# A change to a kernel

A Trainium2 kernel in raw Bass. Each change is traced through the code before it is run; then its result is given, and at the end why.

## The inputs

From the reference program:

~~~python
kernel_name = 'mk_dlrm_tower_d1_rec_r8_e8f7d6'
~~~

The reference program's inputs, by name, type and shape:

~~~text
dense_ctx: float32 [2048, 16]
ids: int32 [2048, 26]
tbl_0: float32 [1250, 32]
tbl_1: float32 [125000, 32]
tbl_2: float32 [1000, 32]
tbl_3: float32 [1250, 32]
tbl_4: float32 [1250, 32]
tbl_5: float32 [12500, 32]
tbl_6: float32 [12500, 32]
tbl_7: float32 [1250, 32]
tbl_8: float32 [125000, 32]
tbl_9: float32 [1250, 32]
tbl_10: float32 [1000, 32]
tbl_11: float32 [1250, 32]
tbl_12: float32 [12500, 32]
tbl_13: float32 [125000, 32]
tbl_14: float32 [1250, 32]
tbl_15: float32 [12500, 32]
tbl_16: float32 [1250, 32]
tbl_17: float32 [1250, 32]
tbl_18: float32 [125000, 32]
tbl_19: float32 [125000, 32]
tbl_20: float32 [1250, 32]
tbl_21: float32 [12500, 32]
tbl_22: float32 [12500, 32]
tbl_23: float32 [1250, 32]
tbl_24: float32 [1250, 32]
tbl_25: float32 [1250, 32]
W_top1: float32 [272, 512]
b_top1: float32 [512]
W_top2: float32 [512, 256]
b_top2: float32 [256]
W_top3: float32 [256, 1]
L0_rec_W1: float32 [128, 26, 26]
L0_rec_b1: float32 [128]
L0_rec_W2: float32 [128, 128, 26]
L0_rec_b2: float32 [128]
~~~

## The kernel

This version passes the check below. Parts that the changes do not touch are left out, as marked.

~~~python
from contextlib import ExitStack
import concourse.bass as bass
from concourse import mybir
P = 128
BATCH, FIELDS, DIM = 2048, 26, 32
TILES = BATCH // P
QUADS = P // DIM
DENSE, HID1, HID2 = 16, 512, 256
M1, M2 = HID1 // P, HID2 // P
HOT = [20, 23, 24, 25, 2, 10]
ORDER = [f for f in range(FIELDS) if f not in HOT] + HOT
HOTS = len(HOT)
COLD = FIELDS - HOTS
HOT_P, HOT_CHUNKS = 125, 10
HOT_CHUNKS_OF = [10, 10, 10, 10, 8, 8]
# ... lines 16 to 21 stand in the diff
K0, L0, U0, V0 = 0, 4, 8, 9
GROUP_OF = [(K0, L0), (L0, U0), (U0, V0), (V0, HALF)]
BLOCK = 32
WITHIN = sum((b - a) * (b - a + 1) // 2 for a, b in GROUP_OF)
KL, KLU = (L0 - K0) * (U0 - L0), U0 - K0
KEPT = KL + KLU
ACROSS = HALF * (HALF + 1) // 2 - WITHIN
ONE_AT, X_AT = WITHIN, BLOCK
NONE_AT = BLOCK + ACROSS
E_AT = 3 * BLOCK
ROWS = [E_AT + HALF, E_AT]
BASE = [0, ROWS[0]]
PAIRS = ROWS[0] + ROWS[1]
COLS = FIELDS + 1
# ... lines 36 to 38 left out
OWN_SLOTS = 3
# ... lines 40 to 44 left out
N_PIECES = 2 * HALF + OWN_SLOTS
TERMS_W = [(b - a) * (HALF - (b - a)) for a, b in GROUP_OF]
TERMS_X = [(U0 - L0) * (HALF - U0) + HALF - V0, (L0 - K0) * (HALF - U0) + HALF - V0, KLU * (HALF - V0), 0]
TERMS = [w + x for w, x in zip(TERMS_W, TERMS_X)]
SPEC = [TERMS[0], TERMS[1], TERMS[2] + KEPT, TERMS[3] + KEPT]
AT_OWN = E_AT
AT_FH = AT_OWN + WITHIN
COMMON = AT_FH + HALF * HALF
WPACK = [[SPEC[g] + COMMON + SPEC[g + 1] for g in (0, 2)] for n in range(2)]
WPACK_AT = [[0, WPACK[0][0]], [sum(WPACK[0]), sum(WPACK[0]) + WPACK[1][0]]]
WPACK_ALL = sum(WPACK[0]) + sum(WPACK[1])
HR = DIM // 2
GR = 8
GROUPS = DIM // GR
GPH = GROUPS // 2
# ... lines 60 to 64 left out
RING = 5
YS = 4
CROSS = [(0, (L0, U0), (K0, L0)), (KL, (U0, V0), (K0, U0)), (KEPT, (V0, HALF), (K0, V0))]
def group(q):
    return [g for g, (a, b) in enumerate(GROUP_OF) if a <= q < b][0]
def bank_columns(n, g):
    return (SPEC[g], 0) if g % 2 == 0 else (0, COMMON)
# ... lines 72 to 80 left out
def wait(engine, sem, count):
    if count > 0:
        engine.wait_ge(sem, count)
def build(nc, ap, tables, out):
    f32, bf16, f16, i32 = mybir.dt.float32, mybir.dt.bfloat16, mybir.dt.float16, mybir.dt.int32
    ALU, ACT = mybir.AluOpType, mybir.ActivationFunctionType
    ctx = ExitStack()
    with ctx:
        def sb(name, shape, dt=f32):
            return ctx.enter_context(nc.sbuf_tensor(name, shape, dt))
        def pb(name, shape):
            return ctx.enter_context(nc.psum_tensor(name, shape, f32))
        def sem(name):
            return ctx.enter_context(nc.semaphore(name))
        idx_all = sb("idx_all", [P, TILES, FIELDS], i32)
        gathered = sb("gathered", [P, RING, FIELDS * DIM])
        et = [sb(f"et{p}", [P, DIM, COLS]) for p in range(2)]
        bd = [sb(f"bd{p}", [P, DIM, QUADS, COLS]) for p in range(2)]
        prod = [sb(f"prod{h}", [P, HR, PAIRS]) for h in range(2)]
        tt = [sb(f"tt{p}", [P, NSLOT, P]) for p in range(2)]
        cw = sb("cw", [P, N_PIECES, P])
        wz1 = sb("wz1", [P, 3, P])
        late = sb("late", [P, 2 * HID1 + M1 * HID2 + M1 * P + M2 * P + 2 * P + 2 * P])
        wt1 = late[:, 0:2 * HID1].rearrange("p (k m) -> p k m", k=2)
        at = 2 * HID1
# ... lines 106 to 114 left out
        y = sb("y", [1, YS, P])
        dense_t = sb("dense_t", [STACK_ROWS, BATCH], bf16)
        wt1d = sb("wt1d", [STACK_ROWS, HID1], bf16)
        small = sb("small", [P, M1 + 2 * M2 + 1])
        bt1, bt2 = small[:, 0:M1], small[:, M1:M1 + M2]
        wt3, b2c = small[:, M1 + M2:M1 + 2 * M2], small[:, M1 + 2 * M2:]
        b2k = sb("b2k", [P, 1])
        ident = sb("ident", [P, P])
        hot_table = sb("hot_table", [HOT_P, HOTS, HOT_CHUNKS, PARTS, DIM], bf16)
        one_hot = sb("one_hot", [P, HOT_CHUNKS, HOTS, P], bf16)
        row_i = sb("row_i", [HOT_P, HOT_CHUNKS], i32)
# ... lines 126 to 132 stand in the diff
        cb_own_blocks = cb_own[:, :, :, :].rearrange("p n (i s) c -> p s (n i) c", s=OWN_SLOTS)
        w2t = bd[1][:, :, :, :].rearrange("p r q s -> p (r q s)")[:, 0:P * FIELDS].rearrange("p (d h) -> p d h", h=P)
        wpack_all = gathered[:, 2:5, :].rearrange("p b f -> p (b f)")[:, 0:WPACK_ALL]
        wpack = [[wpack_all[:, WPACK_AT[n][i]:WPACK_AT[n][i] + WPACK[n][i]] for i in range(2)] for n in range(2)]
# ... lines 137 to 143 stand in the diff
        at += TILES * DENSE
        dense_part = [tt0_mem[:, at:at + TILES * DENSE].bitcast(bf16)[:, i * TILES * DENSE:(i + 1) * TILES * DENSE]
                      .rearrange("p (t f) -> p t f", f=DENSE) for i in range(2)]
# ... lines 147 to 153 stand in the diff
        fold_mem = tt[1][:, :, :].rearrange("p s b -> p (s b)")
        fold_half = fold_mem[:, 0:2 * H3].rearrange("p (n x y d) -> p n x y d", n=2, x=HALF, y=HALF)
        fold_kl = cw[:, :, :].rearrange("p s h -> p (s h)")[:, 0:2 * U0 * STRIPE].rearrange(
# ... lines 157 to 163 left out
        ids_d = nc.dram_tensor("hot_ids_16", (TILES, HOTS * P), f16, kind="Internal").ap()
        ps_t = [pb(f"ps_t{n}", [P, 1024]) for n in range(2)]
        ps_z = pb("ps_z", [P, 512])
        ps_1 = pb("ps_1", [P, 512])
        ps_e = pb("ps_e", [P, 512])
        ps_s = pb("ps_s", [P, 512])
        z1_ps, z2_ps = ps_z[:, 0:P], ps_z[:, P:2 * P]
        ps_2 = ps_1[:, 0:M2 * P]
        y_ps = ps_1[0:1, M2 * P:(M2 + 1) * P]
        e_ps = ps_e[:, 0:HR * COLS].rearrange("p (r s) -> p r s", s=COLS)
        last1_ps = [ps_t[m // 2][:, (m % 2) * 512:(m % 2) * 512 + P] for m in range(M1)]
# ... lines 175 to 194 stand in the diff
        s_fold = sem("s_fold")
        s_own_turned = sem("s_own_turned")
        s_cw_ps, s_cw_ev = sem("s_cw_ps"), sem("s_cw_ev")
        s_hot_parts = sem("s_hot_parts")
        s_wparts = sem("s_wparts")
        s_b2 = sem("s_b2")
        ids_ready = [sem(f"ids_ready{p}") for p in range(2)]
        gather_done = [[sem(f"gather_done{b}{n}") for n in range(2)] for b in range(RING)]
        et_done = sem("et_done")
        one_hot_ready = sem("one_hot_ready")
# ... lines 205 to 221 left out
        DENSE_TURNS = [range(t, t + 4) for t in range(0, TILES, 4)]
        pieces = [(cb_all[:, n, d, :], (S_0 + 1, S_1)[n] + d) for n in range(2) for d in range(HALF)]
        pieces += [(cb_own_turned[:, i * P:(i + 1) * P], S_OWN + i) for i in range(OWN_SLOTS)]
        CW_TURNS = [range(c, min(c + 4, N_PIECES)) for c in range(0, N_PIECES, 4)]
        LAST = TILES - 1
        def hot_count(t):
            return t - FIRST_HOT + 1
        def gathers_of(t, n):
# ... lines 230 to 235 stand in the diff
            sp.dma_start(idx_all[:, :, :], ap["idx"]).then_inc(s_idx, 16)
            sp.dma_start(ids_i[:, :], ap["hot_ids"]).then_inc(s_ids, 16)
            sp.dma_start(wpack_all, ap["wa"]).then_inc(s_pack, 16)
# ... lines 239 to 255 stand in the diff
                wait(sp, z_done, t - 1)
                places = [gx[p], tt[p][:, SLOT_ONE[1], :], tt[p][:, SLOT_ONE[0], :]]
                for i, place in enumerate(places):
                    row, end = GX_FIRST[i], GX_FIRST[i] + GX[i]
                    while row < end:
                        d, a = row // HALF, row % HALF
                        count, at = min(HALF - a, end - row), GX_AT[i] + row - GX_FIRST[i]
                        sp.dma_start(place[at:at + count, :],
                                     tt[p][E_AT + a:E_AT + a + count, S_E + d, :]).then_inc(gx_ready[p], 16)
                        row += count
# ... lines 266 to 281 stand in the diff
            for t in range(TILES - 3, TILES):
                store_y(t)
            for i in range(YS):
                sp.wait_ge(s_out[i], 16 * (TILES // YS))
        @block.gpsimd
        def _(pool):
# ... lines 288 to 291 left out
            nc.gpsimd.iota(row_i[:, :], pattern=[[HOT_P, HOT_CHUNKS]], base=0, channel_multiplier=1
                           ).then_inc(s_rows, 1)
            pool.wait_ge(s_idx, 16)
            for t in range(TILES):
# ... lines 296 to 301 stand in the diff
                        out=gathered[:, b, f * DIM:(f + 1) * DIM], out_offset=None, in_=tables[f],
                        in_offset=bass.IndirectOffsetOnAxis(ap=idx_all[:, t, f:f + 1], axis=0),
                    ).then_inc(gather_done[b][f // HALF], 16)
        @block.vector
        def _(dve):
            nc.vector.memset(dense_s, 0.0).then_inc(s_parts, 1)
            for p in range(2):
                last = nc.vector.memset(et[p][:, :, C_ONE:C_ONE + 1], 1.0)
# ... lines 310 to 315 stand in the diff
            for row, part, _ in STACK:
                if part == 0:
                    nc.vector.tensor_copy(dense_s[:, :, row:row + DENSE], dense_part[0])
            nc.vector.tensor_tensor(dense_n, dense_n, dense_part[0], ALU.subtract).then_inc(s_parts, 1)
# ... lines 320 to 322 left out
            for row, part, _ in STACK:
                if part == 1:
# ... lines 325 to 364 stand in the diff
                    if count:
                        o = cb_all[:, :, :, row:row + count]
                        if second:
                            term = fold_half[:, :, q, p0:q, :].rearrange("p n y d -> p n d y")
# ... lines 369 to 374 stand in the diff
                            "p d (y x) -> p d y x", x=p1 - p0)
                        if second:
                            term = fold_half[:, n, q0:q1, p0:p1, :].rearrange("p x y d -> p d x y")
                        else:
                            term = fold_half[:, n, p0:p1, q0:q1, :].rearrange("p x y d -> p d y x")
                        last = nc.vector.tensor_tensor(o, o, term, ALU.add)
                last.then_inc(s_fold, 1)
            def fold_kept(second):
                for q in range(HALF):
                    row, p0 = within_row(q)
                    g, count = group(q), q - p0 + 1 - second
# ... lines 386 to 389 left out
                    if second:
# ... lines 391 to 393 left out
                    for d0, d1, place in others(g):
                        o = cb_all[:, :, d0:d1, AT_OWN + row:AT_OWN + row + count]
                        nc.vector.tensor_tensor(o, o, term[:, :, place:place + d1 - d0, :], ALU.add)
                xs, ys = (GROUP_OF[1], GROUP_OF[0]) if second else (GROUP_OF[0], GROUP_OF[1])
                at = TERMS_W[int(second)]
                for n in range(2):
                    term = fold_own(*xs, at, at + (ys[1] - ys[0]) * (HALF - U0))[:, n, :, :].rearrange(
                        "p x (y d) -> p x y d", d=HALF - U0).rearrange(
                            "p x y d -> p d x y" if second else "p x y d -> p d y x")
                    o = cb_own[:, n, OWN_FIRST:, 0:KL].rearrange("p d (y x) -> p d y x", x=L0 - K0)
                    nc.vector.tensor_tensor(o, o, term, ALU.add)
                if second:
# ... lines 406 to 409 left out
                last = nc.vector.tensor_tensor(o, o, term, ALU.add)
                last.then_inc(s_fold, 1)
            def one_hots(t):
                dve.wait_ge(ids_ready[t % 2], 16 * (t // 2 + 1))
# ... lines 414 to 420 stand in the diff
                dve.wait_ge(rows_picked[i], hot_count(t))
                fields = ROUNDS[i]
                nf = len(fields)
                f0 = (COLD + fields[0]) * DIM
                nc.vector.tensor_reduce(gathered[:, t % RING, f0:f0 + nf * DIM].rearrange("p (f k) -> p f k", k=DIM),
                                        ps_s[:, 0:nf * PARTS * DIM].rearrange("s (f i d) -> s f d i", i=PARTS, d=DIM),
                                        axis=mybir.AxisListType.X, op=ALU.add).then_inc(rows_placed[i], 1)
            def transposed(t, n):
                p, b = t % 2, t % RING
                wait(dve, bd_ready, t - 1)
                if n == 1:
                    for i in range(2):
                        dve.wait_ge(rows_placed[i], hot_count(t))
                dve.wait_ge(gather_done[b][n], 16 * gathers_of(t, n))
                nc.vector.transpose(
                    et[p][:, :, AT_HALF[n]:AT_HALF[n] + HALF].rearrange("p r f -> p f r"),
# ... lines 437 to 443 stand in the diff
                dve.wait_ge(et_done, 2 * t + n + 1)
                if n == 0:
                    wait(dve, e_read, 2 * t + h)
                else:
                    wait(dve, prod_ready[1 - h], t + h)
                nc.vector.tensor_copy(e_ps[:, :, f0:f0 + HALF], e[:, :, f0:f0 + HALF]).then_inc(e_mirrored, 1)
                if n == 0:
                    wait(dve, t_done[1], GROUPS * (t - 1) + GPH * (h + 1))
                    nc.vector.tensor_copy(prod[h][:, :, E_AT:E_AT + HALF], e[:, :, 0:HALF])
                dve.wait_ge(e_mirrored, mirrored_by(t, h, n))
                def within(q):
                    row, p0 = within_row(q)
                    at, count = BASE[n] + row, q - p0 + 1
                    return nc.vector.tensor_tensor(
                        prod[h][:, :, at:at + count], e[:, :, f0 + p0:f0 + q + 1],
                        e_ps[:, :, f0 + q:f0 + q + 1].broadcast_to([P, HR, count]), ALU.mult)
                def across(row, q0, q1, p0, p1):
                    at, ny, nx = BASE[n] + X_AT + row, q1 - q0, p1 - p0
                    nc.vector.tensor_tensor(
                        prod[h][:, :, at:at + ny * nx].rearrange("p r (y x) -> p r y x", x=nx),
                        e[:, :, f0 + p0:f0 + p1].unsqueeze(2).broadcast_to([P, HR, ny, nx]),
                        e_ps[:, :, f0 + q0:f0 + q1].unsqueeze(3).broadcast_to([P, HR, ny, nx]), ALU.mult)
                for row, (q0, q1), (p0, p1) in CROSS:
                    across(row, q0, q1, p0, p1)
                for q in range(HALF):
                    last = within(q)
                if n == 0:
# ... lines 471 to 508 stand in the diff
                        transposed(s + 1, n)
                if s + 2 < TILES:
                    one_hots(s + 2)
                if s + 1 < TILES:
                    for n in range(2):
                        products(s + 1, 0, n)
# ... lines 515 to 528 stand in the diff
                     dense_bank[i][0:STACK_ROWS, 0:len(ts) * P]).then_inc(s_dn_ev, 1)
            act.wait_ge(s_own0, 1)
# ... lines 531 to 537 stand in the diff
                     bank[:, common + AT_FH:common + COMMON])
                if g >= 2:
                    kept = KL if g == 2 else KEPT
                    at = spec + TERMS[g]
# ... lines 542 to 558 stand in the diff
            def triples_out(t, g, n):
                p = t % 2
                if g == 0 and n == 0:
                    wait(act, z_done, t - 1)
                act.wait_ge(t_done[n], GROUPS * t + g + 1)
                samples = slice(g * GR, (g + 1) * GR)
                c, own = n * C_B, 2 * (1 - n) * BLOCK
                parts = [(0, E_AT, 0, (S_0, S_1)[n], (C_ONE, 0)[n], HALF + 1),
                         (0, BLOCK, E_AT, (S_1, S_0 + 1)[n], c, HALF),
                         (X_AT, BLOCK, own, S_OWN, c + U0 - OWN_FIRST, OWN_SLOTS),
                         (X_AT, BLOCK, own + BLOCK, S_OWN, c + U0 - OWN_FIRST + OWN_SLOTS, OWN_SLOTS)]
                if n == 0:
                    parts.append((E_AT, HALF, E_AT, S_E, C_B, HALF))
                for row, rows, at, s0, c0, count in parts:
                    last = copy(
                        tt[p][at:at + rows, s0:s0 + count, :].rearrange("p s (q r) -> p s q r", q=QUADS)[:, :, :, samples],
                        ps_t[n][row:row + rows, :].rearrange("p (r w) -> p r w", w=RW)[:, :, 0:QUADS * COLS].rearrange(
                            "p r (q s) -> p s q r", q=QUADS)[:, c0:c0 + count, :, :])
                last.then_inc(t_copied[n], 1)
            def z_out(t):
                act.wait_ge(z_done, t + 1)
                wait(act, top1_done, t)
                copy(z[:, 0, :], z1_ps)
                if t == 0:
                    act.wait_ge(s_b2, 1)
                nc.scalar.activation(z[:, 1, :], z2_ps, ACT.Identity, bias=b2k[:, 0:1]).then_inc(z_ready, 1)
            def h1_out(t):
                act.wait_ge(top1_done, t + 1)
                wait(act, top2_done, t)
                if t == 0:
                    act.wait_ge(s_wparts, 5)
                for m in range(M1):
                    last = nc.scalar.activation(h1[:, m, :], ps_1[:, m * P:(m + 1) * P], ACT.Relu,
                                                bias=bt1[:, m:m + 1])
                last.then_inc(h1_ready, 1)
            def h2_out(t):
                act.wait_ge(top2_done, t + 1)
                wait(act, y_done, t)
# ... lines 597 to 600 left out
            def y_out(t):
                act.wait_ge(y_done, t + 1)
                wait(act, s_out[t % YS], 16 * (t // YS))
                copy(y[:, t % YS, :], last_y_ps if t == LAST else y_ps).then_inc(y_ready, 1)
            for q in range(QUADS):
# ... lines 606 to 609 left out
            for q in range(QUADS):
                diagonal(1, q)
            for g in range(GPH):
# ... lines 613 to 617 left out
            for i, turn_pieces in enumerate(CW_TURNS):
                act.wait_ge(s_cw_ps, i + 1)
                bank = cw_bank[i % 2]
# ... lines 621 to 626 stand in the diff
                for n in range(2):
                    triples_out(1, g, n)
            for q in range(QUADS):
                diagonal(2, q)
            for s in range(2, TILES):
# ... lines 632 to 666 left out
        def _(pe):
            pe.wait_ge(s_ident, 1)
            pe.wait_ge(s_parts, 5)
            for i, ts in enumerate(DENSE_TURNS):
                for j, t in enumerate(ts):
# ... lines 672 to 690 stand in the diff
                    if h == 0:
                        pe.wait_ge(bd_ready, t + 1)
                    pe.wait_ge(prod_ready[h], t + 1)
                wait(pe, t_copied[n], GROUPS * t + g)
                for j in range(GR):
                    r = g * GR + j
                    last = nc.tensor.matmul(
                        ps_t[n][0:ROWS[n], j * RW:j * RW + QUADS * COLS],
                        prod[h][:, r - h * HR, BASE[n]:BASE[n] + ROWS[n]],
                        bd[p][:, r, :, :].rearrange("p q s -> p (q s)"), start=True, stop=True)
                last.then_inc(t_done[n], 1)
            def pick_rows(t, i):
                pe.wait_ge(one_hot_ready, hot_count(t))
                wait(pe, rows_placed[1 - i], hot_count(t) - (1 - i))
                for jj, j in enumerate(ROUNDS[i]):
                    chunks = HOT_CHUNKS_OF[j]
                    for c in range(chunks):
                        last = nc.tensor.matmul(ps_s[:, jj * PARTS * DIM:(jj + 1) * PARTS * DIM],
                                                one_hot[0:HOT_P, c, j, :],
                                                hot_table[:, j, c, :, :].rearrange("p i d -> p (i d)"),
                                                start=(c == 0), stop=(c == chunks - 1))
                last.then_inc(rows_picked[i], 1)
            def z2_part(t, lo, hi):
                p = t % 2
                if lo == 0:
                    for n in range(2):
                        pe.wait_ge(t_copied[n], GROUPS * (t + 1))
                    wait(pe, z_ready, t)
                for i in range(lo, hi):
                    nc.tensor.matmul(z2_ps, cw[:, i, :], tt[p][:, pieces[i][1], :],
                                     start=(i == 0), stop=(i == N_PIECES - 1))
            def z1_part(t):
                p = t % 2
                if t == 0:
                    pe.wait_ge(s_wz_added, 1)
                pe.wait_ge(gx_ready[p], MOVED * (t // 2 + 1))
                nc.tensor.matmul(z1_ps, wz1[:, 2, :], gx[p][:, :], start=True, stop=False)
                for n in range(2):
                    last = nc.tensor.matmul(z1_ps, wz1[0:Z1_ROWS[n], n, :], tt[p][0:Z1_ROWS[n], SLOT_ONE[n], :],
                                            start=False, stop=(n == 1))
                last.then_inc(z_done, 1)
            def top1(t):
                if t == 0:
                    pe.wait_ge(s_wparts, 5)
                    pe.wait_ge(s_top, 16 * 2)
                pe.wait_ge(z_ready, t + 1)
                wait(pe, y_ready, t)
                for m in range(M1):
                    cols = slice(m * P, (m + 1) * P)
                    nc.tensor.matmul(ps_1[:, cols], wt1d[:, cols], dense_t[:, t * P:(t + 1) * P],
                                     start=True, stop=False)
                    nc.tensor.matmul(ps_1[:, cols], wt1[:, 0, cols], z[:, 0, :], start=False, stop=False)
                    last = nc.tensor.matmul(ps_1[:, cols], wt1[:, 1, cols], z[:, 1, :], start=False, stop=True)
                last.then_inc(top1_done, 1)
            def top2(t):
                pe.wait_ge(h1_ready, t + 1)
                wait(pe, h2_ready, t)
                wait(pe, y_ready, t)
# ... lines 749 to 753 left out
            def top3(t):
                pe.wait_ge(h2_ready, t + 1)
# ... lines 756 to 769 stand in the diff
                for n in range(2):
                    triples(1, g, n)
            pe.wait_ge(s_fold, 4)
            for i, turn_pieces in enumerate(CW_TURNS):
                if turn_pieces[-1] >= 2 * HALF:
                    pe.wait_ge(s_own_turned, 1)
                wait(pe, s_cw_ev, i - 1)
                bank = cw_bank[i % 2]
                for j, c in enumerate(turn_pieces):
                    last = nc.tensor.transpose(bank[:, j * P:(j + 1) * P], pieces[c][0], ident[:, :])
                last.then_inc(s_cw_ps, 1)
# ... lines 781 to 793 stand in the diff
                triples(s, 0, 0)
                if hot:
                    pick_rows(s + 1, 0)
                triples(s, 0, 1)
                top1(s - 2)
                z2_part(s - 1, 0, 4)
                triples(s, 1, 0)
                if hot:
                    pick_rows(s + 1, 1)
                z2_part(s - 1, 4, 10)
                triples(s, 1, 1)
                z2_part(s - 1, 10, 15)
                triples(s, 2, 0)
                top2(s - 2)
                triples(s, 2, 1)
                z2_part(s - 1, 15, 22)
                top3(s - 2)
                triples(s, 3, 0)
                triples(s, 3, 1)
                z2_part(s - 1, 22, N_PIECES)
                z1_part(s - 1)
            z2_part(LAST, 0, 4)
            top1(LAST - 1)
            z2_part(LAST, 4, 14)
            top2(LAST - 1)
            z2_part(LAST, 14, 22)
            top3(LAST - 1)
            z2_part(LAST, 22, N_PIECES)
# ... lines 822 to 825 left out
            pe.wait_ge(z_ready, TILES)
# ... lines 827 to 841 left out
            for i in range(2):
                pe.wait_ge(rows_placed[i], hot_count(LAST))
# ... lines 844 to 849 left out
def packed_terms():
# ... lines 851 to 873 left out
    for n in range(2):
        own, other = (slice(m * HALF, (m + 1) * HALF) for m in (n, 1 - n))
        f0 = n * HALF
        def terms(w, at, ys, ds, width=None, place=0):
            (y0, y1), (d0, d1) = ys, ds
            width = width or d1 - d0
# ... lines 880 to 882 left out
        for g, (a, b) in enumerate(GROUP_OF):
# ... lines 884 to 892 left out
            if g >= 2:
                x = BASE[n] + X_AT
                w[at:at + KEPT] = w1z[x:x + KEPT]
        for i in range(2):
            w = packs[n][i][SPEC[2 * i]:SPEC[2 * i] + COMMON]
            w[AT_OWN:AT_FH] = w1z[BASE[n]:BASE[n] + WITHIN]
            w[AT_FH:COMMON] = w1q[own, other].reshape(-1)
            w[0:E_AT] = w1p[BASE[1 - n]:BASE[1 - n] + E_AT]
    return np.concatenate([packs[n][i] for n in range(2) for i in range(2)]), z_rows
def laid_out(inputs):
    import numpy as np
    order = np.array(ORDER)
    terms, z_rows = packed_terms()
    w1 = inputs["L0_rec_W1"][:, order][:, :, order]
    rest = [inputs["L0_rec_b1"][:, None], np.zeros((P, 1), np.float32)]
    once = np.concatenate([w1.reshape(P, FIELDS * FIELDS), *rest], axis=1)
    turned = np.concatenate([w1.transpose(0, 2, 1).reshape(P, FIELDS * FIELDS), *rest], axis=1)
    def second(codes):
        single = (codes >= ONE) | (codes % (FIELDS + 1) == 0)
        return np.where(single, ZERO, codes)
    ids = inputs["ids"].reshape(TILES, P, FIELDS)
    arrays = {
        "idx": ids[:, :, order].transpose(1, 0, 2),
        "hot_ids": ids[:, :, HOT].transpose(0, 2, 1).reshape(TILES, HOTS * P),
        "dense": inputs["dense_ctx"].reshape(TILES, P, DENSE).transpose(1, 0, 2),
        "wa": once[:, terms], "wb": turned[:, second(terms)],
        "za": once[:, z_rows].transpose(2, 1, 0), "zb": turned[:, second(z_rows)].transpose(2, 1, 0),
        "w2t": inputs["L0_rec_W2"][:, :, order].transpose(1, 2, 0),
# ... lines 921 to 931 stand in the diff
    arrays["wd"] = wd
    arrays["small"] = np.concatenate([inputs["b_top1"].reshape(M1, P).T, inputs["b_top2"].reshape(M2, P).T,
                                      inputs["W_top3"].reshape(M2, P).T, inputs["L0_rec_b2"][:, None]], axis=1)
    arrays.update({t: inputs[t] for t in TABLES})
    return {name: np.ascontiguousarray(a) for name, a in arrays.items()}
def kernel(**inputs):
    import numpy as np
# ... lines 939 to 942 left out
    arrays, ap = {}, {}
    for name, a in laid_out({k: np.asarray(v) for k, v in inputs.items()}).items():
        arrays[f"in_{name}"] = a
        ap[name] = nc.dram_tensor(f"in_{name}", a.shape, mybir.dt.from_np(a.dtype), kind="ExternalInput").ap()
    out = nc.dram_tensor("out", (BATCH, 1), mybir.dt.float32, kind="ExternalOutput").ap()
    build(nc, ap, [ap[t] for t in TABLES], out)
    result = run_bass_kernel_spmd(nc, [arrays], core_ids=[0])
    return result.results[0]["out"]
~~~

## The check

Each version is built for the chip and then run in the instruction-level simulator with its race detector on. The run must end, and the outputs must be finite and agree with the reference within bounds. A version can fail by a data race, a semaphore race, a deadlock, NaN or inf, wrong values, a read of memory that it has not written, or a refusal by the build. The simulator fills memory that was never written with NaN and refuses most reads of bytes that still belong to an earlier tile. The race detector takes semaphore waits and drains, with what follows from them, as order. Queue order serves between TensorE's matmuls and transposes, except in the row-tile case below; on another engine it does not order a compute instruction's write after an earlier compute instruction's read, whatever the distance. It also counts as data races, when nothing orders them, two engines on one PSUM bank and 32-partition quadrant, reads included; two matmuls from different row tiles of one tiling mode into one bank and quadrant; and two Pool instructions in which different Q7 cores both read or both write the same 16 partitions, the cores being counted from each operand's start partition. A wait on an engine's compute instruction covers its earlier compute instructions. Most reads of SBUF or PSUM bytes last written under another tensor's name are refused, padding included.

## Change 1, to the kernel above

~~~diff
--- before.py
+++ after.py
@@ -16,6 +16,7 @@
 ROUNDS = [range(0, 3), range(3, 6)]
 PARTS = 3
 FIRST_HOT = 0
+PICKS_AT = [17, 21]
 STACK = [(0, 0, 0), (DENSE, 1, 0), (2 * DENSE, 2, 0), (64, 0, 1), (64 + DENSE, 1, 1), (96, 0, 2)]
 STACK_ROWS = 96 + DENSE
 HALF = FIELDS // 2
@@ -126,7 +127,7 @@
         row_no = sb("row_no", [HOT_P, HOT_CHUNKS])
         ids_i = sb("ids_i", [TILES, HOTS * P], i32)
         ids_h = sb("ids_h", [TILES, HOTS * P], f16)
-        ids_b = [sb(f"ids_b{p}", [HOT_P, HOTS, P + 2], f16) for p in range(2)]
+        ids_b = [sb(f"ids_b{p}", [P, HOTS, P + 2], f16) for p in range(2)]
         cb_own = sb("cb_own", [P, 2, OWN_BLOCKS, BLOCK])
         uv_mem = sb("uv_mem", [P, 2 * (HALF - U0) * max(TERMS[2:])])
         cb_all = late[:, 0:2 * HALF * P].rearrange("p (n d c) -> p n d c", n=2, d=HALF)
@@ -137,7 +138,7 @@
         tt0_mem = tt[0][:, :, :].rearrange("p s b -> p (s b)")
         wpack_t = tt0_mem[:, 0:WPACK_ALL]
         HOT_F = HOTS * HOT_CHUNKS * DIM
-        hot_n = tt0_mem[0:HOT_P, WPACK_ALL:WPACK_ALL + HOT_F].rearrange("p (j c d) -> p j c d", j=HOTS, d=DIM)
+        hot_n = tt0_mem[:, WPACK_ALL:WPACK_ALL + HOT_F].rearrange("p (j c d) -> p j c d", j=HOTS, d=DIM)
         at = WPACK_ALL + HOT_F
         dense_flat = tt0_mem[:, at:at + TILES * DENSE]
         dense_n = dense_flat.rearrange("p (t f) -> p t f", f=DENSE)
@@ -147,7 +148,7 @@
         at += TILES * DENSE
         wz1_t = tt0_mem[:, at:at + 3 * P].rearrange("p (i h) -> p i h", h=P)
         assert at + 3 * P <= NSLOT * P
-        wd = prod[0][:, :, :].rearrange("p r c -> p (r c)")[0:STACK_ROWS, 0:HID1]
+        wd = gathered[:, 2:5, :].rearrange("p b f -> p (b f)")[0:STACK_ROWS, WPACK_ALL:WPACK_ALL + HID1]
         dense_s = prod[1][:, :, :].rearrange("p r c -> p (r c)")[:, 0:TILES * STACK_ROWS].rearrange(
             "p (t f) -> p t f", f=STACK_ROWS)
         H3, STRIPE, STRIPE_UV = HALF ** 3, max(TERMS), max(TERMS[2:])
@@ -175,20 +176,20 @@
         last2_ps = [ps_1[:, 0:P], ps_e[:, 0:P]]
         last_y_ps = ps_s[0:1, 0:P]
         dense_bank = [ps_z, ps_1, ps_e, ps_s]
-        base_bank = [ps_z[:, :], ps_1[:, :], ps_e[:, :], ps_s[:, :], ps_t[0][:, 0:512], ps_t[0][:, 512:],
-                     ps_t[1][:, 0:512], ps_t[1][:, 512:]]
+        base_bank = [ps_z[:, :], ps_1[:, :], ps_t[0][:, 0:512], ps_t[0][:, 512:], ps_t[1][:, 0:512], ps_t[1][:, 512:]]
         cw_bank = [ps_z, ps_1]
         s_idx, s_pack, s_w2, s_dense = sem("s_idx"), sem("s_pack"), [sem("s_w2a"), sem("s_w2b")], sem("s_dense")
         s_wz, s_hot, s_ids, s_wd, s_top = sem("s_wz"), sem("s_hot"), sem("s_ids"), sem("s_wd"), sem("s_top")
         s_small = sem("s_small")
         s_ident0, s_ident, s_rows = sem("s_ident0"), sem("s_ident"), sem("s_rows")
         s_parts = sem("s_parts")
-        s_ids_d = sem("s_ids_d")
+        s_ids_16, s_ids_d = sem("s_ids_16"), sem("s_ids_d")
+        s_row_no = sem("s_row_no")
         s_packed = sem("s_packed")
         s_wz_added = sem("s_wz_added")
         s_ones = sem("s_ones")
         s_prodc = sem("s_prodc")
-        s_zero = sem("s_zero")
+        s_zero = [sem(f"s_zero{p}") for p in range(2)]
         s_own0 = sem("s_own0")
         s_dn_ps, s_dn_ev = sem("s_dn_ps"), sem("s_dn_ev")
         s_base_ps, s_base_ev = sem("s_base_ps"), sem("s_base_ev")
@@ -230,6 +231,11 @@
             whole = HALF if n == 0 else HALF
             cold = HALF if n == 0 else HALF - HOTS
             return sum(whole if u < FIRST_HOT else cold for u in range(t % RING, t + 1, RING))
+        def spread_ids(queue, t):
+            wait(queue, one_hot_ready, hot_count(t - 2))
+            queue.dma_start(ids_b[t % 2][:, :, 0:P], ids_d[t:t + 1, :].rearrange("a (j s) -> a j s", s=P)
+                            .partition_broadcast(P).rearrange("p a j s -> p (a j) s")
+                            ).then_inc(ids_ready[t % 2], 16)
         block = ctx.enter_context(nc.Block())
         @block.sync
         def _(sp):
@@ -239,17 +245,12 @@
             sp.dma_start(wpack_t, ap["wb"]).then_inc(s_pack, 16)
             w2_half = [slice(i * HALF, (i + 1) * HALF) for i in range(2)]
             sp.dma_start(w2t[:, w2_half[0], :], ap["w2t"][:, w2_half[0], :]).then_inc(s_w2[0], 16)
-            sp.dma_start(wd, ap["wd"]).then_inc(s_wd, 16)
             sp.dma_start(hot_n, ap["hot"]).then_inc(s_hot, 16)
             sp.dma_start(w2t[:, w2_half[1], :], ap["w2t"][:, w2_half[1], :]).then_inc(s_w2[1], 16)
+            sp.dma_start(wd, ap["wd"]).then_inc(s_wd, 16)
             sp.dma_start(wz1[:, :, :], ap["za"]).then_inc(s_wz, 16)
             sp.dma_start(wz1_t, ap["zb"]).then_inc(s_wz, 16)
             sp.dma_start(small[:, :], ap["small"]).then_inc(s_small, 16)
-            def spread_ids(t):
-                wait(sp, one_hot_ready, hot_count(t - 2))
-                sp.dma_start(ids_b[t % 2][:, :, 0:P], ids_d[t:t + 1, :].rearrange("a (j s) -> a j s", s=P)
-                             .partition_broadcast(HOT_P).rearrange("p a j s -> p (a j) s")
-                             ).then_inc(ids_ready[t % 2], 16)
             def move_gx(t):
                 p, k = t % 2, t // 2
                 sp.wait_ge(t_copied[0], GROUPS * (t + 1))
@@ -266,16 +267,14 @@
             def store_y(t):
                 sp.wait_ge(y_ready, t + 1)
                 sp.dma_start(out[t * P:(t + 1) * P, :].rearrange("b a -> a b"), y[:, t % YS, :]).then_inc(s_out[t % YS], 16)
-            sp.wait_ge(s_hot_parts, 1)
-            sp.dma_start(ids_d, ids_h[:, :]).then_inc(s_ids_d, 16)
             sp.wait_ge(s_ids_d, 16)
-            spread_ids(0)
-            spread_ids(1)
-            spread_ids(2)
+            spread_ids(sp, 2)
+            sp.wait_ge(s_base_ps, FIELDS)
+            sp.dma_start(bd[1][:, :, :, :].rearrange("p r q s -> p (r q s)"), ap["zeros"]).then_inc(s_zero[1], 16)
             sp.wait_ge(s_cw_ps, len(CW_TURNS))
             for t in range(TILES):
                 if t + 3 < TILES:
-                    spread_ids(t + 3)
+                    spread_ids(sp, t + 3)
                 move_gx(t)
                 if t >= 3:
                     store_y(t - 3)
@@ -296,6 +295,7 @@
                 b = t % RING
                 if t == 2:
                     pool.wait_ge(s_base_ps, FIELDS)
+                    pool.wait_ge(s_wparts, 5)
                 wait(pool, et_done, 2 * (t - RING + 1))
                 for f in range(FIELDS if t < FIRST_HOT else COLD):
                     pool.indirect_dma_start(
@@ -310,6 +310,10 @@
             last.then_inc(s_ones, 1)
             nc.vector.memset(cb_all[:, :, :, AT_OWN + WITHIN:], 0.0)
             nc.vector.memset(cb_own[:, :, :, :], 0.0).then_inc(s_own0, 1)
+            dve.wait_ge(s_ids, 16)
+            nc.vector.tensor_copy(ids_h[:, :], ids_i[:, :]).then_inc(s_ids_16, 1)
+            dve.wait_ge(s_rows, 1)
+            nc.vector.tensor_copy(row_no[:, :], row_i[:, :]).then_inc(s_row_no, 1)
             dve.wait_ge(s_dense, 16)
             nc.vector.tensor_copy(dense_part[0], dense_n).then_inc(s_parts, 1)
             dve.wait_ge(s_parts, 2)
@@ -325,40 +329,19 @@
                     nc.vector.tensor_copy(dense_s[:, :, row:row + DENSE], dense_part[1])
             nc.vector.tensor_tensor(dense_s[:, :, 2 * DENSE:3 * DENSE], dense_n, dense_part[1], ALU.subtract
                                     ).then_inc(s_parts, 1)
-            dve.wait_ge(s_ids, 16)
-            nc.vector.tensor_copy(ids_h[:, :], ids_i[:, :]).then_inc(s_hot_parts, 1)
-            dve.wait_ge(s_rows, 1)
-            nc.vector.tensor_copy(row_no[:, :], row_i[:, :]).then_inc(s_hot_parts, 1)
             dve.wait_ge(s_pack, 32)
             nc.vector.tensor_tensor(wpack_all, wpack_all, wpack_t, ALU.add).then_inc(s_packed, 1)
-            lower, last_part = slice(64, STACK_ROWS), slice(96, STACK_ROWS)
-            dve.wait_ge(s_wd, 16)
-            nc.vector.tensor_copy(wt1d[0:64, :], wd[0:64])
-            for i, (rows, left) in enumerate(((lower, lower), (lower, last_part))):
-                nc.vector.tensor_copy(wt1d[rows, :], wd[rows]).then_inc(s_wparts, 1)
-                dve.wait_ge(s_wparts, 2 * i + 1)
-                nc.vector.tensor_tensor(wd[left], wd[left], wt1d[left, :], ALU.subtract).then_inc(s_wparts, 1)
-                dve.wait_ge(s_wparts, 2 * i + 2)
-            nc.vector.tensor_copy(wt1d[last_part, :], wd[last_part]).then_inc(s_wparts, 1)
-            dve.wait_ge(s_hot, 16)
-            for i in range(PARTS):
-                nc.vector.tensor_copy(hot_table[:, :, :, i, :], hot_n).then_inc(s_hot_parts, 1)
-                dve.wait_ge(s_hot_parts, 2 * i + 3)
-                if i < PARTS - 1:
-                    nc.vector.tensor_tensor(hot_n, hot_n, hot_table[:, :, :, i, :], ALU.subtract).then_inc(s_hot_parts, 1)
-                    dve.wait_ge(s_hot_parts, 2 * i + 4)
-            HOT_PARTS_DONE = 2 + 2 * PARTS - 1
-            dve.wait_ge(s_wz, 32)
-            nc.vector.tensor_tensor(wz1[:, :, :], wz1[:, :, :], wz1_t, ALU.add).then_inc(s_wz_added, 1)
-            dve.wait_ge(s_dn_ps, len(DENSE_TURNS))
-            dve.wait_ge(s_wparts, 5)
-            for h in range(2):
-                for n in range(2):
-                    at, none = BASE[n] + ONE_AT, BASE[n] + NONE_AT
-                    nc.vector.memset(prod[h][:, :, none:none + E_AT - NONE_AT], 0.0)
-                    last = nc.vector.memset(prod[h][:, :, at:at + 1], 1.0)
-            last.then_inc(s_prodc, 1)
-            def fold(second):
+            def dense_weights():
+                lower, last_part = slice(64, STACK_ROWS), slice(96, STACK_ROWS)
+                dve.wait_ge(s_wd, 16)
+                nc.vector.tensor_copy(wt1d[0:64, :], wd[0:64])
+                for i, (rows, left) in enumerate(((lower, lower), (lower, last_part))):
+                    nc.vector.tensor_copy(wt1d[rows, :], wd[rows]).then_inc(s_wparts, 1)
+                    dve.wait_ge(s_wparts, 2 * i + 1)
+                    nc.vector.tensor_tensor(wd[left], wd[left], wt1d[left, :], ALU.subtract).then_inc(s_wparts, 1)
+                    dve.wait_ge(s_wparts, 2 * i + 2)
+                nc.vector.tensor_copy(wt1d[last_part, :], wd[last_part]).then_inc(s_wparts, 1)
+            def fold_within(second):
                 for q in range(HALF):
                     row, p0 = within_row(q)
                     count = q - p0 + 1 - second
@@ -369,6 +352,7 @@
                         else:
                             term = fold_half[:, :, p0:q + 1, q, :].rearrange("p n x d -> p n d x")
                         nc.vector.tensor_tensor(o, o, term, ALU.add)
+            def fold_across(second):
                 for row, (q0, q1), (p0, p1) in CROSS:
                     for n in range(2):
                         o = cb_all[:, n, :, X_AT + row:X_AT + row + (q1 - q0) * (p1 - p0)].rearrange(
@@ -414,7 +398,7 @@
                 for i in range(2):
                     wait(dve, rows_picked[i], hot_count(t - 1))
                 for c in range(HOT_CHUNKS):
-                    last = nc.vector.tensor_scalar(one_hot[0:HOT_P, c, :, :], ids_b[t % 2][:, :, 0:P],
+                    last = nc.vector.tensor_scalar(one_hot[0:HOT_P, c, :, :], ids_b[t % 2][0:HOT_P, :, 0:P],
                                                    row_no[:, c:c + 1], None, ALU.is_equal)
                 last.then_inc(one_hot_ready, 1)
             def place_rows(t, i):
@@ -437,7 +421,7 @@
                     gathered[:, b, n * HALF * DIM:(n + 1) * HALF * DIM].rearrange("p (f k) -> p f k", k=DIM)
                 ).then_inc(et_done, 1)
             def mirrored_by(t, h, n):
-                return t * 4 + (n * 2 + h if t == 0 else h * 2 + n) + 1
+                return 4 * t + 2 * h + n + 1
             def products(t, h, n):
                 e = et[t % 2][:, h * HR:(h + 1) * HR, :]
                 f0 = AT_HALF[n]
@@ -471,38 +455,69 @@
                     last.then_inc(e_read, 1)
                 if n == 1:
                     last.then_inc(prod_ready[h], 1)
+            dve.wait_ge(s_dn_ps, len(DENSE_TURNS))
+            for h in range(2):
+                for n in range(2):
+                    at, none = BASE[n] + ONE_AT, BASE[n] + NONE_AT
+                    nc.vector.memset(prod[h][:, :, none:none + E_AT - NONE_AT], 0.0)
+                    last = nc.vector.memset(prod[h][:, :, at:at + 1], 1.0)
+            last.then_inc(s_prodc, 1)
+            dve.wait_ge(s_row_no, 1)
             one_hots(0)
+            dve.wait_ge(s_hot, 16)
+            hot_rows = hot_n[0:HOT_P]
+            for i in range(PARTS):
+                nc.vector.tensor_copy(hot_table[:, :, :, i, :], hot_rows).then_inc(s_hot_parts, 1)
+                dve.wait_ge(s_hot_parts, 2 * i + 1)
+                if i < PARTS - 1:
+                    nc.vector.tensor_tensor(hot_rows, hot_rows, hot_table[:, :, :, i, :], ALU.subtract
+                                            ).then_inc(s_hot_parts, 1)
+                    dve.wait_ge(s_hot_parts, 2 * i + 2)
             transposed(0, 0)
             dve.wait_ge(s_prodc, 1)
             dve.wait_ge(s_ones, 1)
-            dve.wait_ge(s_base_ev, FIELDS)
+            dve.wait_ge(s_dn_ev, len(DENSE_TURNS))
+            products(0, 0, 0)
             place_rows(0, 0)
-            products(0, 0, 0)
+            dense_weights()
+            dve.wait_ge(s_wz, 32)
+            nc.vector.tensor_tensor(wz1[:, :, :], wz1[:, :, :], wz1_t, ALU.add).then_inc(s_wz_added, 1)
             place_rows(0, 1)
-            products(0, 1, 0)
             transposed(0, 1)
-            for h in range(2):
-                products(0, h, 1)
+            products(0, 0, 1)
+            for n in range(2):
+                products(0, 1, n)
             one_hots(1)
             dve.wait_ge(s_own0, 1)
-            fold(0)
+            dve.wait_ge(s_base_ev, FIELDS)
+            fold_within(0)
             place_rows(1, 0)
+            fold_across(0)
+            place_rows(1, 1)
             dve.wait_ge(s_fold, 1)
-            fold(1)
+            fold_within(1)
+            fold_across(1)
             transposed(1, 0)
-            place_rows(1, 1)
+            products(1, 0, 0)
             transposed(1, 1)
-            for n in range(2):
-                products(1, 0, n)
+            products(1, 0, 1)
             dve.wait_ge(s_fold, 2)
             fold_kept(0)
             dve.wait_ge(s_fold, 3)
             fold_kept(1)
-            for s in range(1, TILES):
+            for n in range(2):
+                products(1, 1, n)
+            one_hots(2)
+            transposed(2, 0)
+            products(2, 0, 0)
+            for n in range(2):
+                place_rows(2, n)
+            transposed(2, 1)
+            products(2, 0, 1)
+            one_hots(3)
+            for s in range(2, TILES):
                 for n in range(2):
                     products(s, 1, n)
-                if s == 1:
-                    one_hots(2)
                 if s + 1 < TILES:
                     for n in range(2):
                         place_rows(s + 1, n)
@@ -515,14 +530,19 @@
         @block.scalar
         def _(act):
             act.dma_start(dense_n, ap["dense"]).then_inc(s_dense, 16)
+            act.wait_ge(s_ids_16, 1)
+            act.dma_start(ids_d, ids_h[:, :]).then_inc(s_ids_d, 16)
             def copy(dst, src):
                 return nc.scalar.activation(dst, src, ACT.Copy)
-            def zero(p):
-                return nc.scalar.activation(bd[p][:, :, :, :].rearrange("p r q s -> p r (q s)"),
+            def zero():
+                return nc.scalar.activation(bd[0][:, :, :, :].rearrange("p r q s -> p r (q s)"),
                                             ident[:, 0:QUADS * COLS].unsqueeze(1).broadcast_to([P, DIM, QUADS * COLS]),
                                             ACT.Copy, scale=0.0)
             act.wait_ge(s_ident, 1)
-            zero(0).then_inc(s_zero, 1)
+            zero().then_inc(s_zero[0], 1)
+            act.wait_ge(s_ids_d, 16)
+            for t in range(2):
+                spread_ids(act, t)
             for i, ts in enumerate(DENSE_TURNS):
                 act.wait_ge(s_dn_ps, i + 1)
                 copy(dense_t[:, ts[0] * P:(ts[-1] + 1) * P],
@@ -531,7 +551,7 @@
             for x in range(FIELDS):
                 n, q = x // HALF, x % HALF
                 g = group(q)
-                bank, (common, spec) = base_bank[x % 8], bank_columns(n, g)
+                bank, (common, spec) = base_bank[x % len(base_bank)], bank_columns(n, g)
                 act.wait_ge(s_base_ps, x + 1)
                 copy(cb_all[:, 1 - n, q, 0:AT_FH], bank[:, common:common + AT_FH])
                 copy(fold_half[:, n, q, :, :].rearrange("p y d -> p (y d)"),
@@ -542,17 +562,14 @@
                     copy(cb_own[:, 1 - n, OWN_FIRST + q - U0, 0:kept], bank[:, at:at + kept])
                 copy(fold_own(q, q + 1, 0, TERMS[g])[:, 1 - n, :, :].rearrange("p x c -> p (x c)"),
                      bank[:, spec:spec + TERMS[g]]).then_inc(s_base_ev, 1)
-            act.wait_ge(s_base_ps, FIELDS)
-            zero(1).then_inc(s_zero, 1)
-            act.wait_ge(s_small, 16)
-            nc.scalar.mul(b2k[:, :], b2c, float(DIM)).then_inc(s_b2, 1)
             def diagonal(t, q):
                 p = t % 2
                 rows = slice(q * DIM, (q + 1) * DIM)
                 if q == 0:
                     wait(act, t_done[1], GROUPS * (t - 1))
                     act.wait_ge(et_done, 2 * t + 2)
-                    act.wait_ge(s_zero, min(t + 1, 2))
+                    if t < 2:
+                        act.wait_ge(s_zero[p], (1, 16)[p])
                 last = copy(bd[p][rows, :, q, :], et[p][rows, :, :])
                 if q == QUADS - 1:
                     last.then_inc(bd_ready, 1)
@@ -621,6 +638,8 @@
                 last = copy(cw[:, turn_pieces[0]:turn_pieces[-1] + 1, :].rearrange("p s h -> p (s h)"),
                             bank[:, 0:len(turn_pieces) * P])
                 last.then_inc(s_cw_ev, 1)
+            act.wait_ge(s_small, 16)
+            nc.scalar.mul(b2k[:, :], b2c, float(DIM)).then_inc(s_b2, 1)
             act.dma_start(wt1[:, :, :], ap["wt1"]).then_inc(s_top, 16)
             act.dma_start(wt2[:, :, :], ap["wt2"]).then_inc(s_top, 16)
             for g in range(GPH, GROUPS):
@@ -672,19 +691,6 @@
                     last = nc.tensor.transpose(dense_bank[i][0:STACK_ROWS, j * P:(j + 1) * P], dense_s[:, t, :],
                                                ident[:, :])
                 last.then_inc(s_dn_ps, 1)
-            pe.wait_ge(s_packed, 1)
-            for x in range(FIELDS):
-                n, g = x // HALF, group(x % HALF)
-                if x % HALF == 0:
-                    pe.wait_ge(s_w2[n], 16)
-                if x < 4:
-                    pe.wait_ge(s_dn_ev, x + 1)
-                wait(pe, s_base_ev, x - 7)
-                width = SPEC[g] + COMMON
-                at = 0 if g % 2 == 0 else SPEC[g - 1]
-                nc.tensor.matmul(base_bank[x % 8][:, 0:width], w2t[:, x, :], wpack[n][g // 2][:, at:at + width],
-                                 start=True, stop=True).then_inc(s_base_ps, 1)
-            pe.wait_ge(s_base_ev, FIELDS)
             def triples(t, g, n):
                 p, h = t % 2, g // GPH
                 if g % GPH == 0 and n == 0:
@@ -756,14 +762,27 @@
                 for c in range(M2):
                     last = nc.tensor.matmul(y_ps, wt3[:, c:c + 1], h2[:, c, :], start=(c == 0), stop=(c == M2 - 1))
                 last.then_inc(y_done, 1)
-            pe.wait_ge(s_hot_parts, 7)
-            for i in range(2):
-                pick_rows(0, i)
+            pe.wait_ge(s_packed, 1)
+            pe.wait_ge(s_dn_ev, len(DENSE_TURNS))
+            for x in range(FIELDS):
+                n, g = x // HALF, group(x % HALF)
+                if x % HALF == 0:
+                    pe.wait_ge(s_w2[n], 16)
+                wait(pe, s_base_ev, x + 1 - len(base_bank))
+                width = SPEC[g] + COMMON
+                at = 0 if g % 2 == 0 else SPEC[g - 1]
+                nc.tensor.matmul(base_bank[x % len(base_bank)][:, 0:width], w2t[:, x, :],
+                                 wpack[n][g // 2][:, at:at + width], start=True, stop=True).then_inc(s_base_ps, 1)
+                if x == PICKS_AT[0]:
+                    pe.wait_ge(s_hot_parts, 5)
+                if x in PICKS_AT:
+                    pick_rows(0, PICKS_AT.index(x))
+            pe.wait_ge(s_base_ev, FIELDS)
             pe.wait_ge(s_prodc, 1)
             for g in range(GROUPS):
                 for n in range(2):
                     triples(0, g, n)
-                if g == 2:
+                if g == 1:
                     pick_rows(1, 0)
             pick_rows(1, 1)
             for g in range(GPH):
@@ -781,13 +800,12 @@
             triples(1, GPH, 0)
             triples(1, GPH, 1)
             pick_rows(2, 0)
+            triples(1, GPH + 1, 0)
             pe.wait_ge(s_cw_ev, len(CW_TURNS))
             z2_part(0, 0, 10)
-            triples(1, GPH + 1, 0)
+            triples(1, GPH + 1, 1)
             pick_rows(2, 1)
-            z2_part(0, 10, 20)
-            triples(1, GPH + 1, 1)
-            z2_part(0, 20, N_PIECES)
+            z2_part(0, 10, N_PIECES)
             z1_part(0)
             for s in range(2, TILES):
                 hot = s + 1 < TILES
@@ -921,11 +939,12 @@
         "wt1": inputs["W_top1"][0:2 * P].reshape(2, P, HID1).transpose(1, 0, 2),
         "wt2": inputs["W_top2"].reshape(M1, P, HID2).transpose(1, 0, 2),
     }
-    hot = np.zeros((HOT_P, HOTS, HOT_CHUNKS, DIM), np.float32)
+    hot = np.zeros((P, HOTS, HOT_CHUNKS, DIM), np.float32)
     for j, f in enumerate(HOT):
         chunks = HOT_CHUNKS_OF[j]
-        hot[:, j, 0:chunks] = inputs[f"tbl_{f}"].reshape(chunks, HOT_P, DIM).transpose(1, 0, 2)
+        hot[0:HOT_P, j, 0:chunks] = inputs[f"tbl_{f}"].reshape(chunks, HOT_P, DIM).transpose(1, 0, 2)
     arrays["hot"] = hot
+    arrays["zeros"] = np.zeros((P, DIM * QUADS * COLS), np.float32)
     wd = np.zeros((STACK_ROWS, HID1), np.float32)
     for row, _, _ in STACK:
         wd[row:row + DENSE] = inputs["W_top1"][2 * P:]
~~~

### Trace

1. Hunks in order.
- PICKS_AT = [17, 21] is new. ids_b grows from 125 to 128 partitions, and hot_n to all partitions.
- wd moves from prod[0] to gathered[:, 2:5] after WPACK_ALL.
- base_bank shrinks from 8 to 6 (ps_e and ps_s leave).
- s_ids_16, s_row_no and the s_zero pair are new.
- spread_ids takes a queue. SP drops the ids_d store and spreads 0 and 1, and zeroes bd[1] by DMA.
- Pool waits s_wparts >= 5 at t == 2.
- DVE setup and the first tiles are reordered; mirrored_by changes.
- ACT stores ids_d, spreads tiles 0 and 1, and scales b2k later.
- PE runs the base loop after the dense turns, with picks of tile 0 inside it.
- Host: "hot" has 128 rows, and "zeros" is added.

2. wd placement. gathered[:, 2:5] holds 3*832 = 2496 floats. HALF = 13; group sizes are 4, 4, 1, 4. WITHIN = 10+10+1+10 = 31. KL = 16, KLU = 8, KEPT = 24. TERMS_W = [36, 36, 12, 36]. U0 = 8, V0 = 9: TERMS_X = [4*5+4, 4*5+4, 32, 0] = [24, 24, 32, 0]. TERMS = [60, 60, 44, 36]; SPEC = [60, 60, 68, 60]. ACROSS = 91-31 = 60; E_AT = 96. COMMON = 96+31+169 = 296. WPACK = 60+296+60 = 416 and 68+296+60 = 424, so WPACK_ALL = 1680. wd takes 1680..2191, inside 2496. Rows 0:112 fit.

3. Who touches those bytes later? Pool tile 2 begins gathering into ring slot 2 after `pool.wait_ge(s_base_ps, FIELDS)` and `pool.wait_ge(s_wparts, 5)`. The fifth increment sits on the last copy of wd in dense_weights. The first copy, `wt1d[0:64, :], wd[0:64]`, is an earlier DVE instruction, and a wait on an engine's compute instruction covers its earlier compute instructions. wpack bytes are read by PE base matmuls, covered by s_base_ps. Slots 3 and 4 follow in Pool order. Reads of gathered data use the same tensor name, so that rule holds.

4. Does Pool's wait make a cycle? s_wparts reaches 5 in dense_weights, after products(0,0,0) and place_rows(0,0). place_rows(0,0) needs rows_picked[0] >= 1, made by PE after base x = 17. PE needs s_packed, s_dn_ev 4, s_base_ev up to 17+1-6 = 12, s_hot_parts 5 and one_hot_ready 1. Hot parts run 1, 2, 3, 4, 5, all before transposed(0,0) on DVE. ACT's base copies wait on s_own0 and s_base_ps only. transposed(0,0) needs tile-0 gathers, and Pool's tiles 0 and 1 precede the new wait. No cycle here.

5. products(0,0,0) now precedes DVE's wait for the base copies. It writes e_ps (bank ps_e). ps_e was dense bank 2; DVE waits `s_dn_ev, len(DENSE_TURNS)`, so ACT has read it. ps_e is out of base_bank, so nothing else uses it then. place_rows reads ps_s; PE's picks write it after s_dn_ev 4. The base no longer uses ps_s.

6. pick_rows(0, 1) at x = 21 waits `wait(pe, rows_placed[1 - i], hot_count(t) - (1 - i))`: rows_placed[0] >= 1. place_rows(0,0) follows the x = 17 pick on DVE. For i = 0 the wait is rows_placed[1] >= 0, skipped. DVE then does dense_weights (wd DMA), wz1 (s_wz 32), then place_rows(0,1) awaiting x = 21. PE at 21 needs base_ev 16, from ACT. No cycle.

7. SP: `sp.wait_ge(s_ids_d, 16)`, then spread_ids(sp, 2) waits one_hot_ready >= hot_count(0) = 1. All SP input DMAs but that of `ap["zeros"]` precede that. DVE gives s_ids_16 after s_ids, first in the SP queue. ACT zero() and the spread precede s_dn_ps. Closed without a loop.

8. one_hots(0) on DVE waits s_row_no; row_no is written after s_rows. It also needs ids_b. ids_ready[0] has increments from ACT (t = 0) and SP (t = 2). Tile 2's spread waits one_hot_ready 1, which follows DVE's wait on ids_ready[0] >= 16, so no mixed counts. ids_ready[1]: t = 1 on ACT, t = 3 on SP after `one_hot_ready >= 2`. Ordered too. ids_b padding P:P+2 is not read. The 128-partition destination is written in full by partition_broadcast(P).

9. SP after spread(2): s_base_ps 26, then bd[1] zero DMA. bd[1] holds w2t, read by PE matmuls; s_base_ps 26 covers them. ACT diagonal(1,0) waits s_zero[1] >= 16 and writes afterwards. The w2t DMAs are complete by s_w2 waits on PE. diagonal(0,·) waits s_zero[0] >= 1. For t >= 2 the zero is inherited. The zeros shape P x DIM*QUADS*COLS = 3456*4 columns matches, and both sides are f32.

10. prod memset on DVE now precedes dense weights. dense_s lives in prod[1] and is read by PE transposes; `dve.wait_ge(s_dn_ps, 4)` covers them. wd no longer sits in prod[0], so the memsets there clobber nothing. Are prod rows previously written under another name? Same tensor.

11. mirrored_by = 4t+2h+n+1. e_mirrored increments must follow (h, n) order. Tile 0: products (0,0,0), (0,0,1), then (0,1,0), (0,1,1): 1, 2, 3, 4. Tile 1: (1,0,0), (1,0,1), later (1,1,0), (1,1,1). Tile 2: (2,0,0) and (2,0,1) come after products(1,1,n): 9, 10. The loop from s = 2 gives (2,1,n), then (3,0,n). Order matches.

12. Mirror waits on e_ps reuse. n == 0: `wait(dve, e_read, 2*t + h)`; e_read is raised in n == 0 products. (0,1,0): e_read >= 1, satisfied. n == 1: prod_ready[1-h] >= t+h. (0,0,1): prod_ready[1] >= 0, skipped. (0,1,1): prod_ready[0] >= 1, raised by (0,0,1). Does (0,1,0)'s mirror, writing columns 0:13, overlap reads of (0,0,1), columns of half 1? Disjoint by AT_HALF. (1,0,0): e_read >= 2. Good. (1,0,1): prod_ready[1] >= 1, raised. (1,1,1): prod_ready[0] >= 2. (2,0,1): prod_ready[1] >= 2, after (1,1,1). Sound.

13. prod reuse. products(1,0,0) waits t_done[1] >= GROUPS*0 + GPH*1 = 2. GROUPS = 4, GPH = 2. PE's triples(0, 0..1) need bd_ready 1, prod_ready[0] 1; diagonal(0) on ACT comes after its base copies and needs et_done 2. After g == 1, pick_rows(1, 0) needs one_hot_ready 2 and rows_placed[1] >= 1. one_hots(1) follows products(0,1,n) on DVE. PE then needs prod_ready[1] 1, raised. pick_rows(1,1) needs rows_placed[0] >= 2: place_rows(1,0), placed after fold_within(0), which needs s_base_ev 26. DVE place_rows(1,1) then waits on PE's pick_rows(1,1), after triples(0,2..3). Those wait t_copied from ACT, which triples_out tile 0; ACT's gates are t_done, z_done skipped, and diagonal(1): s_zero[1], et_done 4. et_done 4 is transposed(1,1), on DVE after place_rows(1,1). ACT prints diagonal(0,q), then omitted lines, diagonal(1,q), then for g in GPH triples. If tile 0's triples_out stands in the omitted 606-609, PE proceeds; the printed change leaves that order alone.

14. Is the remaining wait of products(1,1,n) safe? It needs t_done[1] >= 4: triples(0,3,1), before PE's `s_fold 4`. s_fold 4 comes from fold_kept(1), before products(1,1,n). PE between runs triples(1, 0..1), needing bd_ready 2 and prod_ready[0] 2, raised by products(1,0,1) before the fold_kept calls. Then CW turns, then triples(1, GPH, 0), needing prod_ready[1] 2: products(1,1,1). Then pick_rows(2, 0) needs one_hot_ready 3: one_hots(2) follows products(1,1,n). ids spread 2 was done by SP.

15. DVE next: transposed(2,0) has `wait(dve, bd_ready, 1)`, fine, and gathers of tile 2. products(2,0,0) waits t_done[1] >= 4+2 = 6: triples(1,1,1), done before CW. place_rows(2,0) needs pick_rows(2,0), place_rows(2,1) needs pick_rows(2,1). PE between: triples(1,3,0), s_cw_ev, z2_part(0,0,10) with t_copied 4, triples(1,3,1), pick_rows(2,1) awaiting rows_placed[0] >= 3. ACT must copy triples of tile 1: triples_out(1,g,0) at g == 0 waits z_done >= 0, skipped. Then (1,2), (1,3) need only t_done. triples(1,3,1) waits t_copied[1] >= 7. Closed.

16. one_hots(3) needs ids_ready[1] >= 32: SP's spread 3, inside SP's loop at t = 0 before move_gx(0), after s_cw_ps all. PE finished CW before. It waits one_hot_ready >= 2. Also one_hots(3) waits rows_picked 3, met. SP move_gx(0) blocks only later. In the loop s = 2: products(2,1,n) waits t_done[1] >= 8: triples(1,3,1), met. place_rows(3,·) match PE picks(3); one_hots(4) waits spread 4, at SP t = 1 after move_gx(0). That needs t_copied 4 and z_done skipped; fine.

17. ACT b2k moved after CW copies, before z_out(0)'s s_b2 wait on the same queue: s_small is unconditional. The read of b2c is fine.

18. fold split: `last.then_inc(s_fold, 1)` remains in fold_across; fold_within(1) waits s_fold >= 1 first. fold_within(0) and fold_across(0) write different row ranges (AT_OWN versus X_AT), or different columns; all follow s_base_ev. place_rows(1,·) between write gathered only. fold_mem lies in tt[1], written by ACT's triples_out(1), which needs PE triples(1,0); that needs prod_ready[0] 2, raised before fold_kept. Does fold_kept read tt[1]? Its fold_own lines are left out, but triples(1,0..) outputs are copied only after CW on ACT, which follows s_fold 4 through s_cw_ps. fold_kl lies in cw, written after s_cw_ps too; closed by `act.wait_ge(s_cw_ps, i + 1)`.

19. hot_n at tt0: read by DVE before tile 0's triples_out writes tt[0]; wz1_t likewise. Chain: triples_out(0) follows triples(0,0,0), which needs prod_ready[0] 1 from products(0,0,1), after the wz1 add on DVE. hot_n DMA's three padding rows (125..127) are covered: PE waits s_hot_parts after DVE's s_hot. wpack_t: s_packed. Closed. hot_n offset unchanged.

20. DVE in-place and partition starts: wt1d rows at 64 and 96 with wd same quadrants. one_hot inputs at ids_b[0:125], starting at partition 0. PSUM quadrants: PE base writes ps_1 or ps_z while ACT reads them, each gated by s_base_ev x-5; x = 6 reuses bank 0 after ev 1. First use of ps_z/ps_1 follows s_dn_ev 4; ps_t was unused. triples(0) follow s_base_ev 26. cw_bank ps_z/ps_1 come after too.

21. Forecast: every moved wait appears to have a counterpart. The riskiest access is wd inside gathered, closed by `pool.wait_ge(s_wparts, 5)`; next is the early e_ps write, closed by `dve.wait_ge(s_dn_ev, len(DENSE_TURNS))`. The left-out ACT lines remain a small risk. A pass is expected.

Verdict before the run: it passes the check (chance of passing: 77 in 100).

### Result

The version passed the check. It also gave the right result on a Trainium2 chip.

## Why change 1 passed

A near version failed with a data race:

~~~text
RaceCondition: Single-core race (core 0)
WRITE(tt0) without proper synchronization with prior op WRITE(tt0) that updates s_wz to 32, but this WRITE only waited on s_wz >= 0. The prior op is SDMA packets on HWDGE queue of SP (qSPDynamicHW) engines 0,1,2,3,4,5,6,7,8,9,10,11,12,13,14,15 (#9 on engine 0).
Prior Instruction I-61 :  SP DMACopy out=[dt.float32@tt0_set+4112:[[5632, 128], [1, 384]]] in=[dt.float32@in_zb_set:[[384, 128], [1, 384]]] queue=qSPDynamicHW mode=Copy oob_is_err=True cce_op=AluOpType.bypass single_packet=False ant_dge_precooked=True  update:S[s_wz]+=16
[cut]
~~~

From that version to this one:

~~~diff
--- before.py
+++ after.py
@@ -481,4 +481,6 @@
             place_rows(0, 0)
             dense_weights()
+            dve.wait_ge(s_wz, 32)
+            nc.vector.tensor_tensor(wz1[:, :, :], wz1[:, :, :], wz1_t, ALU.add).then_inc(s_wz_added, 1)
             place_rows(0, 1)
             transposed(0, 1)
@@ -493,17 +495,15 @@
             fold_across(0)
             place_rows(1, 1)
+            dve.wait_ge(s_fold, 1)
+            fold_within(1)
+            fold_across(1)
             transposed(1, 0)
             products(1, 0, 0)
             transposed(1, 1)
             products(1, 0, 1)
-            dve.wait_ge(s_fold, 1)
-            fold_within(1)
-            fold_across(1)
             dve.wait_ge(s_fold, 2)
             fold_kept(0)
             dve.wait_ge(s_fold, 3)
             fold_kept(1)
-            dve.wait_ge(s_wz, 32)
-            nc.vector.tensor_tensor(wz1[:, :, :], wz1[:, :, :], wz1_t, ALU.add).then_inc(s_wz_added, 1)
             for n in range(2):
                 products(1, 1, n)
~~~

The riskiest spot is the staging of `wz1_t` inside `tt[0]`, memory that tile 0's own data later overwrites. Its offset is WPACK_ALL 1680 + HOT_F 1920 + 256 + 256 = 4112, and it holds 3*128 = 384 floats. The message names exactly these bytes: `tt0_set+4112` with `[1, 384]`, filled from `in_zb`.

In this version `dve.wait_ge(s_wz, 32)` and the wz1 add come before `place_rows(0, 1)` and `products(0, 0, 1)`. The latter raises `prod_ready[0]`. PE's `triples(0, ...)` wait for that, and ACT's `triples_out(0, ...)` wait for `t_done`. Every write of `tt[0]` by tile 0 is therefore ordered after the DMA and after the add that reads it.

The near version put that wait after `fold_kept(1)`, later than `prod_ready[0]` of tile 0. A write of `tt0` then had seen only `s_wz >= 0`. The message is cut before it names that writer; likely it is one of ACT's `triples_out(0, ...)` copies. The rule comes from the message: when an HWDGE DMA has written bytes, an engine's later write to the same bytes needs a semaphore wait, direct or through other engines, that covers the DMA. The Trainium skill's DMA page agrees that data has landed only at the full count.

The other moved lines, `dve.wait_ge(s_fold, 1)`, `fold_within(1)` and `fold_across(1)`, touch no `s_wz`. This version passed on the simulator and gave the right result on a chip.

The trace in hindsight. The forecast was right. Step 19 decided it: "products(0,0,1), after the wz1 add on DVE" is the chain whose absence raced in the near version, though step 21 ranked `wd` as riskier.

False details:
- Step 7, "s_ids, first in the SP queue": the `idx_all` DMA is first and `ids_i` second.
- Step 9, "3456*4 columns": DIM*QUADS*COLS = 32*4*27 = 3456 columns.
- Step 13, "ACT prints diagonal(0,q)": only `for q in range(QUADS):` is printed there and its body is left out.
- Step 18, "(AT_OWN versus X_AT)": `fold_within` writes `cb_all[:, :, :, row:row + count]`, without `AT_OWN`; the rows at `AT_OWN + row` are written by `fold_kept`.
- Step 18, "copied only after CW on ACT": PE's `triples(1, 1, n)` stand before the CW turns and wait for `t_copied[n]` to reach 5, so tile 1's group 0 is copied before them, in left-out ACT lines; the printed copies after CW start at group `GPH`.

Step 13's deadlock check rested on left-out ACT lines, and step 12's disjoint columns on `AT_HALF`, whose values are not printed. The pass settles the doubt about deadlock, and that about the early `e_ps` write in the simulated run.

To carry over. When setup work is moved among the first tiles, check for each staging view laid over a working buffer that the wait on its DMA and its last read still come before the signal that lets another engine overwrite that buffer.
